# A change to a kernel

A Trainium2 kernel in raw Bass. Each change is traced through the code before it is run; then its result is given, and at the end why.

## The inputs

From the reference program:

~~~python
kernel_name = 'mk_conv_seq_d4_conv_nchw64_r4_4caf64'
~~~

The reference program's inputs, by name, type and shape:

~~~text
x: float32 [8, 16, 64, 64]
L0_conv_gn_w: float32 [16]
L0_conv_gn_b: float32 [16]
L0_conv_gate_w: float32 [16, 16]
L0_conv_gate_b: float32 [16]
L0_conv_upd_w: float32 [16, 16]
L0_conv_upd_b: float32 [16]
L1_conv_w1: float32 [96, 16]
L1_conv_g1: float32 [96]
L1_conv_b1: float32 [96]
L1_conv_m1: float32 [96]
L1_conv_v1: float32 [96]
L1_conv_wd: float32 [96, 1, 3, 3]
L1_conv_g2: float32 [96]
L1_conv_b2: float32 [96]
L1_conv_m2: float32 [96]
L1_conv_v2: float32 [96]
L1_conv_we: float32 [8, 16, 96]
L1_conv_g3: float32 [16]
L1_conv_b3: float32 [16]
L1_conv_m3: float32 [16]
L1_conv_v3: float32 [16]
L1_conv_wr: float32 [8, 16]
L1_conv_br: float32 [8]
L2_conv_w1: float32 [16, 16, 3, 3]
L2_conv_b1: float32 [16]
L2_conv_ow1: float32 [18, 16, 3, 3]
L2_conv_ob1: float32 [18]
L2_conv_g1: float32 [16]
L2_conv_be1: float32 [16]
L2_conv_w2: float32 [16, 16, 3, 3]
L2_conv_b2: float32 [16]
L2_conv_ow2: float32 [18, 16, 3, 3]
L2_conv_ob2: float32 [18]
L2_conv_g2: float32 [16]
L2_conv_be2: float32 [16]
L3_conv_centers1: float32 [16, 144]
L3_conv_gamma1: float32 [16]
L3_conv_beta1: float32 [16]
L3_conv_centers2: float32 [16, 144]
L3_conv_gamma2: float32 [16]
L3_conv_beta2: float32 [16]
~~~

## The kernel

This version passes the check below. Parts that the changes do not touch are left out, as marked.

~~~python
from contextlib import ExitStack
import numpy as np
import concourse.bass as bass
from concourse import mybir
F32 = mybir.dt.float32
I32 = mybir.dt.int32
BF16 = mybir.dt.bfloat16
ALU = mybir.AluOpType
ACT = mybir.ActivationFunctionType
AX = mybir.AxisListType
P = 128
B, C, H, W = 8, 16, 64, 64
N = H * W
CH = 512
NCH = N // CH
CR = CH // W
HID, NT = 96, B * 96 // P
E = 8
K = 9
PW = W + 2
PADN = PW * PW
XW = W + 4
XN = XW * XW
BLK = 16
BR = H // BLK
BPX = BR * W
HR = BR + 4
HB = HR * XW
OR = 6
OG, OLAST = H // OR, H % OR
OM = OR * 2 * K
OK = (OR + 2) * C
EPS = 1e-5
D2_EPS = 1e-12
REACH = 67
SPAN = REACH + 1
NG = 5
VEC = {}
# ... lines 39 to 44 left out
NVEC = sum(w for _, w in VEC.values())
WREP = {}
# ... lines 47 to 50 left out
NWREP = sum(w for _, w in WREP.values())
CONST = {}
# ... lines 53 to 55 left out
NCONST = sum(w for _, w in CONST.values())
# ... lines 57 to 59 left out
    def put(name, value):
        o, w = CONST[name]
        c[:, o:o + w] = value
# ... lines 63 to 74 left out
def build(nc, x, const, entries, vectors, weights, offset_weights, out):
    with ExitStack() as ctx:
        SIZE = 53200
        arena = ctx.enter_context(nc.sbuf_tensor("arena", [P, SIZE], F32))
        taken = [0]
        def place(width, at=None):
            if at is None:
                at = taken[0]
                taken[0] += width
            assert at + width <= SIZE, (at, width)
            return at
        def ap(at, dims, p0=0, pn=P):
            return bass.AP(arena, at + p0 * SIZE, [[SIZE, pn]] + [list(d) for d in dims])
        def cols(at, n, p0=0, pn=P):
            return ap(at, [[1, n]], p0, pn)
        CON = place(NCONST)
        VE = place(NVEC)
        WR = place(NWREP)
        def con(name, i=0, n=None):
            o, w = CONST[name]
            return cols(CON + o + i, w if n is None else n)
        def vec(name, i=0, n=1, pn=P):
            o, _ = VEC[name]
            return cols(VE + o + i, n, 0, pn)
        SMALL = place(720)
        small_at = [SMALL]
        def small(n):
            small_at[0] += n
            assert small_at[0] <= SMALL + 720
            return small_at[0] - n
        MATS = place(2 * P + 2 * NT * P + K * P)
        W_GATE, W_UPD, W_HID = MATS, MATS + P, MATS + 2 * P
        W_OUT = W_HID + NT * P
        W_DIAG = W_OUT + NT * P
        W_SAMP = place(K * P, MATS)
        ZERO = place(CH // 2, W_SAMP + K * P)
        W_DT = [place(K * P, ZERO + CH // 2), MATS]
        W_OFF = place(3 * OM, W_DT[0] + K * P)
        assert W_OFF + 3 * OM <= MATS + 2 * P + 2 * NT * P + K * P
        BIG = taken[0]
        T_HID = [place(N) for _ in range(NT)]
        T_PAD = [place(PADN) for _ in range(4)]
        XIN = place(N)
        XA = T_PAD[0]
        XB = BIG
        GRP = BIG + C * HB
        GN_ = C * W
        OFFC = GRP
        YA = BIG
        OFFB = XA + XN
        XC = OFFB
        TXY = OFFB + 2 * K * BPX
        TROW = 3 * W
        TT = TXY + 6 * K * W
        TMP = TT + 3 * 9 * W
        ST = TMP + 3 * GN_
        YB = ST + 3 * GN_
        place(0, YB + GN_)
        PROJ = T_PAD[3] + PADN - 2 * CH
        xa_d = nc.dram_tensor("padded_image", [B, C, XN], F32, kind="Internal").ap()
        rows_d = nc.dram_tensor("padded_image_by_rows", [XW, C, B, XW], F32, kind="Internal").ap()
        off_d = nc.dram_tensor("offsets", [H, 2 * K, B, W], F32, kind="Internal").ap()
        y_d = nc.dram_tensor("sampled", [C, B * BLK, BPX], F32, kind="Internal").ap()
        flag_d = nc.dram_tensor("reach", [P, 2 * K], F32, kind="Internal").ap()
        psum = ctx.enter_context(nc.psum_tensor("psum", [P, 8, CH], F32))
        def ps(bank, off, n, pn=P):
            return psum[0:pn, bank, off:off + n]
        def ap_ps(bank, dims):
            return bass.AP(psum, bank * CH, [[8 * CH, P]] + [list(d) for d in dims])
        def sem(name):
            return ctx.enter_context(nc.semaphore(name))
        s_const, s_vec, s_wrep, s_x = sem("const_loaded"), sem("vec_loaded"), sem("weights_loaded"), sem("x_loaded")
        s_out = sem("out_stored")
        s_v, s_a, s_g = sem("vector_chain"), sem("scalar_chain"), sem("gpsimd_chain")
        s_stat, s_grp, s_var, s_std, s_coef = (sem("stats_ready"), sem("group_sums_ready"), sem("variance_ready"),
                                               sem("deviation_ready"), sem("coefficients_ready"))
        s_w0, s_w1, s_wo = sem("gate_weights_ready"), sem("hidden_weights_ready"), sem("out_weights_ready")
        s_hn = sem("normed_ready")
        s_gate, s_upd = sem("gate_products_ready"), sem("update_products_ready")
        s_g_act, s_blend = sem("gate_chunks_ready"), sem("update_chunks_ready")
        s_xsum, s_pool_w, s_route, s_rsig = (sem("layer0_ready"), sem("pooled_weights_ready"),
                                             sem("routing_logits_ready"), sem("routing_ready"))
        s_rl = sem("routing_biased")
        s_bn, s_bnstd = sem("bn_variance_ready"), sem("bn_deviation_ready")
        s_bnc = sem("bn_coefficients_ready")
        s_padz = sem("hidden_padding_cleared")
        s_c1, s_c1_free = sem("hidden_products_ready"), sem("hidden_banks_free")
# ... lines 162 to 167 left out
        s_prod, s_padd = sem("depthwise_products_by_scalar"), sem("depthwise_sums_by_gpsimd")
# ... lines 169 to 174 left out
        s_oc, s_oe = sem("offset_products_ready"), sem("offsets_written")
        s_xd, s_xb, s_od = sem("padded_image_stored"), sem("block_image_loaded"), sem("offsets_stored")
        s_ob = [sem("first_rows_offsets_loaded"), sem("other_rows_offsets_loaded")]
        s_am = sem("block_maxima_ready")
        s_fd, s_fb = sem("reach_stored"), sem("reach_loaded")
        s_tn, s_ab = sem("tents_ready"), sem("distances_to_neighbours_ready")
        s_t0, s_tg = sem("first_tent_products_ready"), sem("tent_products_by_gpsimd_ready")
        s_gv, s_gp = sem("vector_groups_ready"), sem("gpsimd_groups_ready")
        s_tr, s_st, s_cn = sem("samples_turned"), sem("turned_samples_copied"), sem("samples_contracted")
        s_acc, s_yb, s_ys, s_ya = (sem("row_accumulated"), sem("row_copied"), sem("row_stored"),
                                   sem("convolution_loaded"))
        s_rw, s_ro, s_rs, s_rp = (sem("far_weights_ready"), sem("far_offsets_spread"), sem("far_samples_ready"),
                                  sem("far_products_ready"))
        s_any, s_fc = sem("farthest_known"), sem("far_chain")
        s_gc = sem("gpsimd_products_ready")
        s_z = sem("zeros_ready")
        s_held = sem("held")
        s_nrm = sem("normed_relu_ready")
        s_dw3, s_cz = sem("distance_weights_ready"), sem("second_padding_cleared")
        s_sq, s_box = sem("squares_ready"), sem("box_sums_ready")
        s_dp, s_d2, s_dist = sem("distance_products_ready"), sem("squared_distances_ready"), sem("distances_ready")
        s_x3, s_fin, s_res = sem("second_input_ready"), sem("final_sums_ready"), sem("results_ready")
        AHEAD = 3
        STEPS = BR * K
        block = ctx.enter_context(nc.Block())
        ORDER = [0, 4, 5, 1, 2, 3]
        PADBUF = {0: 0, 4: 3, 5: 2, 1: 1, 2: 0, 3: 1}
        BY_VECTOR, BY_TENSOR, BY_GPSIMD = [0, 1, 2, 3], 4, 5
        HALF = N // 2
        PROD = T_HID[3]
        STAT, MV, GV, NC_ = small(6 * NCH), small(4), small(4), small(4)
        ROUT, ROUTL = small(NT * E), small(NT * E)
        KO = small(NT * C)
        BN = small(4 * NT)
        BV = small(2 * NT + 1)
        S3, B3 = small(1), small(1)
        WDS = small(NT * K)
        XS = small(1)
        FMAX = small(2 * K)
        COUNT = small(1)
        ENTRY = small(6)
        LAST = small(1)
        C2 = small(2)
        T0, T1, T2, T3, T4, T5 = T_HID
        FSEL, FW = GRP, GRP + P
        FO = FW + P
        FTY, FTX, FROW, FACC = (FO + (2 + i) * BPX for i in range(4))
        FALL = TXY
        FKEY = FALL + P * 2 * K
        FHIT = FKEY + K * BLK
        FATTR = FHIT + K * BLK
        FREACH = FATTR + 6 * K * BLK
        FNUMBER = FREACH + 2 * K * BLK
        FTAP = FNUMBER + K * BLK
        SQ3 = BIG
        HS3 = SQ3 + XN
        V3 = HS3 + PW * W
        D3 = V3 + N
        XP3 = D3 + N
        OUT3 = V3
        assert XP3 + XN <= XA and OFFB == XA + XN
        def xa_rows(ch):
            return ap(XA + (ch * CR + 2) * XW + 2, [[XW, CR], [1, W]])
        def pad_rows(buf, row, col):
            return ap(buf + row * PW + col, [[PW, CR], [1, W]])
        def loaded(eng, at, low, high):
            return eng.value_load(cols(at, 1, 0, 1).bitcast(I32), min_val=low, max_val=high)
        def neighbours(row, dx, j, i):
            return ap(XB + (j * XW + dx + i) + row * XW, [[HB, C], [1, W]])
        def tent(dx, m):
            return ap(TT + (dx * 9 + m) * W, [[0, C], [1, W]])
        def grp(dx, g):
            return ap(GRP + (dx * NG + g) * GN_, [[W, C], [1, W]])
        def tent_products(engine, s_):
            dy, dx = divmod(s_, 3)
            at = TXY + dy * 6 * TROW + dx * W
            return engine.tensor_tensor(ap(TT + dx * 9 * W, [[3 * W, 3], [W, 3], [1, W]]),
                                        ap(at, [[TROW, 3], [0, 3], [1, W]]),
                                        ap(at + 3 * TROW, [[0, 3], [TROW, 3], [1, W]]), ALU.mult)
        @block.sync
        def _(sp):
            sp.dma_start(cols(XIN, N), x.rearrange("b c h w -> (b c) (h w)")).then_inc(s_x, 16)
            sp.dma_start(cols(CON, NCONST), const).then_inc(s_const, 16)
            sp.dma_start(cols(VE, NVEC), vectors).then_inc(s_vec, 16)
            sp.dma_start(cols(WR, NWREP), weights).then_inc(s_wrep, 16)
            sp.sem_inc(s_ys, 16)
            for L in range(2):
                half = [(0, OG * 2 // 5), (OG * 2 // 5, OG)]
                for h, (ready, row, end) in enumerate(((NCH // 2, 0, H // 2 + 2), (NCH, H // 2 + 2, XW))):
                    sp.wait_ge(s_xa, NCH * L + ready)
                    for b in range(B):
                        sp.dma_start(rows_d[row:end, :, b, :].rearrange("h c x -> c h x"),
                                     ap(XA + row * XW, [[XW, end - row], [1, XW]], b * C, C)).then_inc(s_rd, 16)
                    if h == 0:
                        if L == 0:
# ... lines 270 to 272 left out
                    g0, g1 = half[h]
                    sp.dma_start(ap(XC + g0 * B * XW, [[B * XW, g1 - g0], [1, B * XW]], 0, OK),
                                 bass.AP(rows_d.tensor, (g0 * OR + 1) * C * B * XW,
                                         [[B * XW, OK], [OR * C * B * XW, g1 - g0], [1, B * XW]])
                                 ).then_inc(s_xc[h], 16)
                sp.dma_start(cols(XC + OG * B * XW, B * XW, 0, (OLAST + 2) * C),
                             bass.AP(rows_d.tensor, (OG * OR + 1) * C * B * XW,
                                     [[B * XW, (OLAST + 2) * C], [1, B * XW]])).then_inc(s_xc[1], 16)
                sp.dma_start(xa_d.rearrange("b c n -> (b c) n"), cols(XA, XN)).then_inc(s_xd, 16)
                sp.wait_ge(s_xd, 16 * (L + 1))
                for b in range(B):
# ... lines 284 to 298 left out
                with sp.Fori(0, BR - 1) as r:
                    sp.wait_ge(s_yb, r + (BR * L + 2))
                    sp.dma_start(y_d.rearrange("o p n -> p o n")[:, :, bass.ds(r * W, W)],
                                 ap(YB, [[W, C], [1, W]])).then_inc(s_ys, 16)
                sp.wait_ge(s_am, L + 1)
                sp.dma_start(flag_d, cols(FMAX, 2 * K)).then_inc(s_fd, 16)
                sp.wait_ge(s_fd, 16 * (L + 1))
                sp.wait_ge(s_gp, STEPS * (L + 1) + AHEAD)
                sp.dma_start(cols(FALL, P * 2 * K, 0, 1),
                             flag_d.rearrange("p k -> (p k)").unsqueeze(0)).then_inc(s_fb, 16)
                sp.dma_start(cols(FNUMBER, 5 * K * BLK, 0, 1),
                             entries.rearrange("k q -> (k q)").unsqueeze(0)).then_inc(s_fb, 16)
                sp.wait_ge(s_yb, BR * (L + 1) + 1)
                sp.dma_start(y_d.rearrange("o p n -> p o n")[:, :, (BR - 1) * W:BR * W],
                             ap(YB, [[W, C], [1, W]])).then_inc(s_ys, 16)
                sp.wait_ge(s_ys, 16 * BR * (L + 1) + 16)
                sp.dma_start(cols(YA, N),
                             y_d.rearrange("o (b q) n -> b o (q n)", b=B)).then_inc(s_ya, 16)
            for ch in range(NCH):
                sp.wait_ge(s_res, ch + 1)
                sp.dma_start(out.rearrange("b c h w -> (b c) (h w)")[:, ch * CH:(ch + 1) * CH],
                             cols(OUT3 + ch * CH, CH)).then_inc(s_out, 16)
            sp.wait_ge(s_out, 16 * NCH)
            sp.wait_ge(s_held, 2 * BR)
        @block.vector
        def _(dve):
            v = nc.vector
            count = [0]
            def link(ins):
                count[0] += 1
                ins.then_inc(s_v, 1)
                dve.wait_ge(s_v, count[0])
            def channel_stats(n, src, mask_cols, shift=None):
                for ch in range(NCH):
                    ins = v.bn_stats(cols(STAT + 6 * ch, 6), cols(src + ch * CH, CH))
                link(ins)
                link(v.bn_aggr(cols(MV, 2), cols(STAT, 6 * NCH)))
                if shift is not None:
                    link(v.tensor_tensor(cols(MV, 1), cols(MV, 1), shift, ALU.add))
                v.scalar_tensor_tensor(cols(MV + 1, 1), cols(MV, 1), cols(MV, 1), cols(MV + 1, 1), ALU.mult,
                                       ALU.add).then_inc(s_stat, 1)
            def norm_coefficients(n, count_, gamma, beta, shift=None):
                dve.wait_ge(s_grp, n + 1)
                link(v.tensor_scalar(cols(GV, 2), ps(0, 0, 2), 1.0 / count_, None, ALU.mult))
                link(v.tensor_tensor(cols(GV + 2, 1), cols(GV, 1), cols(GV, 1), ALU.mult))
                link(v.tensor_tensor(cols(GV + 2, 1), cols(GV + 1, 1), cols(GV + 2, 1), ALU.subtract))
                v.tensor_scalar(cols(GV + 2, 1), cols(GV + 2, 1), EPS, None, ALU.add).then_inc(s_var, 1)
                dve.wait_ge(s_std, n + 1)
                link(v.reciprocal(cols(NC_ + 2, 1), cols(GV + 3, 1)))
                link(v.tensor_tensor(cols(NC_, 1), cols(NC_ + 2, 1), gamma, ALU.mult))
                if shift is not None:
                    link(v.tensor_tensor(cols(GV, 1), cols(GV, 1), shift, ALU.subtract))
                link(v.tensor_tensor(cols(NC_ + 3, 1), cols(GV, 1), cols(NC_, 1), ALU.mult))
                v.tensor_tensor(cols(NC_ + 1, 1), beta, cols(NC_ + 3, 1), ALU.subtract).then_inc(s_coef, 1)
            dve.wait_ge(s_x, 16)
            channel_stats(0, XIN, None)
            dve.wait_ge(s_const, 16)
            dve.wait_ge(s_vec, 16)
            dve.wait_ge(s_wrep, 16)
            def by_image(at, name, width):
                o, _ = CONST["same_image"]
                return v.tensor_tensor(ap(at, [[width, B], [1, width]]),
                                       ap(WR + WREP[name][0], [[0, B], [1, width]]),
                                       ap(CON + o, [[C, B], [0, width]]), ALU.mult)
            by_image(W_GATE, "gate", C).then_inc(s_w0, 1)
            by_image(W_UPD, "upd", C).then_inc(s_w0, 1)
            norm_coefficients(0, 2, vec("gn_w"), vec("gn_b"))
            by_image(W_HID, "w1", HID).then_inc(s_w1, 1)
            v.tensor_scalar(cols(BV, NT), vec("v1", 0, NT), EPS, None, ALU.add)
            v.tensor_scalar(cols(BV + NT, NT), vec("v2", 0, NT), EPS, None, ALU.add)
            v.tensor_scalar(cols(BV + 2 * NT, 1), vec("v3"), EPS, None, ALU.add).then_inc(s_bn, 1)
            for ch in range(NCH):
                dve.wait_ge(s_g_act, ch + 1)
                link(v.tensor_scalar(cols(T3 + ch * CH, CH), cols(T1 + ch * CH, CH), -1.0, 1.0, ALU.mult, ALU.add))
                dve.wait_ge(s_upd, ch + 1)
                v.scalar_tensor_tensor(cols(T0 + ch * CH, CH), ps(4 + ch % 4, 0, CH), vec("upd_b"),
                                       cols(T3 + ch * CH, CH), ALU.add, ALU.mult).then_inc(s_blend, 1)
            dve.wait_ge(s_blend, NCH)
# ... lines 377 to 391 left out
            link(v.reciprocal(cols(BV, 2 * NT + 1), cols(BV, 2 * NT + 1)))
            link(v.tensor_tensor(cols(BN, NT), cols(BV, NT), vec("g1", 0, NT), ALU.mult))
            link(v.tensor_tensor(cols(BN + 2 * NT, NT), cols(BV + NT, NT), vec("g2", 0, NT), ALU.mult))
            link(v.tensor_tensor(cols(S3, 1), cols(BV + 2 * NT, 1), vec("g3"), ALU.mult))
            link(v.tensor_tensor(cols(BN + NT, NT), vec("m1", 0, NT), cols(BN, NT), ALU.mult))
            link(v.tensor_tensor(cols(BN + 3 * NT, NT), vec("m2", 0, NT), cols(BN + 2 * NT, NT), ALU.mult))
            link(v.tensor_tensor(cols(B3, 1), vec("m3"), cols(S3, 1), ALU.mult))
            link(v.tensor_tensor(cols(BN + NT, NT), vec("b1", 0, NT), cols(BN + NT, NT), ALU.subtract))
            link(v.tensor_tensor(cols(BN + 3 * NT, NT), vec("b2", 0, NT), cols(BN + 3 * NT, NT), ALU.subtract))
            link(v.tensor_tensor(cols(B3, 1), vec("b3"), cols(B3, 1), ALU.subtract))
            v.tensor_tensor(ap(WDS, [[K, NT], [1, K]]), ap(VE + VEC["wd"][0], [[K, NT], [1, K]]),
                            ap(BN + 2 * NT, [[1, NT], [0, K]]), ALU.mult).then_inc(s_bnc, 1)
            dve.wait_ge(s_bnc, 1)
            def diagonals(t):
                v.tensor_tensor(ap(W_DIAG, [[P, K], [1, P]]), ap(CON + CONST["ident"][0], [[0, K], [1, P]]),
                                ap(WDS + t * K, [[1, K], [0, P]]), ALU.mult).then_inc(s_diag, 1)
            diagonals(BY_TENSOR)
            dve.wait_ge(s_route, 1)
            v.scalar_tensor_tensor(ap(ROUTL, [[E, NT], [1, E]]), ap_ps(7, [[E, NT], [1, E]]), 1.0 / N,
                                   ap(VE + VEC["br"][0], [[0, NT], [1, E]]), ALU.mult, ALU.add).then_inc(s_rl, 1)
            dve.wait_ge(s_rsig, 1)
            def mix_experts():
                link(v.tensor_tensor(ap(W_OUT, [[E * C, NT], [C, E], [1, C]]),
                                     ap(WR + WREP["we"][0], [[E * C, NT], [C, E], [1, C]]),
                                     ap(ROUT, [[E, NT], [1, E], [0, C]]), ALU.mult))
                link(v.tensor_reduce(ap(KO, [[C, NT], [1, C]]), ap(W_OUT, [[E * C, NT], [1, C], [C, E]]), AX.X,
                                     ALU.add))
                link(v.memset(cols(W_OUT, NT * P), 0.0))
                for t in range(NT):
                    for p0 in range(0, P, 32):
                        b = (t * P + p0) // HID
                        ins = v.tensor_copy(ap(W_OUT + t * P + b * C, [[1, C]], p0, 32),
                                            ap(KO + t * C, [[1, C]], p0, 32))
                ins.then_inc(s_wo, 1)
            mix_experts()
            for t in BY_VECTOR:
                buf, dst = T_PAD[PADBUF[t]], T_HID[t]
                shifted = lambda dy, dx: ap(buf + dy * PW + dx, [[PW, H], [1, W]])
                full = ap(dst, [[W, H], [1, W]])
                dve.wait_ge(s_relu, NCH * (ORDER.index(t) + 1))
                if dst == PROD:
                    dve.wait_ge(s_padd, 2 * (K - 1))
                link(v.tensor_scalar(cols(buf, PADN), cols(buf, PADN), 6.0, None, ALU.min))
                link(v.tensor_scalar(full, shifted(0, 0), cols(WDS + t * K, 1), cols(BN + 3 * NT + t, 1),
                                     ALU.mult, ALU.add))
                for k in range(1, K):
                    link(v.scalar_tensor_tensor(full, shifted(k // 3, k % 3), cols(WDS + t * K + k, 1), full,
                                                ALU.mult, ALU.add))
                v.tensor_scalar(cols(dst, N), cols(dst, N), 0.0, 6.0, ALU.max, ALU.min).then_inc(s_dwv, 1)
            dve.wait_ge(s_dwv, len(BY_VECTOR))
            link(v.memset(cols(XA, XN), 0.0))
            for ch in range(NCH):
                dve.wait_ge(s_projn, ch + 1)
                v.tensor_tensor(xa_rows(ch), ap(PROJ + (ch % 2) * CH, [[W, CR], [1, W]]),
                                ap(XIN + ch * CH, [[W, CR], [1, W]]), ALU.add).then_inc(s_xa, 1)
            def sample_weights(L):
                if L == 0:
                    v.memset(cols(ZERO, CH // 2), 0.0).then_inc(s_z, 1)
                v.tensor_tensor(ap(W_SAMP, [[8, K * C], [1, 8]]),
                                ap(WR + WREP[f"sw{L}"][0], [[1, K * C], [0, 8]]),
                                ap(CON + CONST["px8"][0], [[0, K * C], [1, 8]]), ALU.mult).then_inc(s_sw, 1)
            def reach(L):
                dve.wait_ge(s_ob[1], 16 * B * (L + 1))
                v.tensor_reduce(cols(FMAX, 2 * K), ap(OFFB, [[W, 2 * K], [2 * K * W, BR], [1, W]]), AX.XY, ALU.max,
                                apply_absolute_value=True).then_inc(s_am, 1)
            def sample_row(L, r):
# ... lines 458 to 470 left out
                    def product(m, dst):
                        j, i = divmod(m, 3)
                        return v.tensor_tensor(dst, neighbours(r + dy, dx, j, i), tent(dx, m), ALU.mult)
# ... lines 474 to 485 left out
            ROW_LINKS = 3 * K
            def far_link(ins, last=False):
                ins.then_inc(s_fc, 1)
                if last:
                    dve.wait_ge(s_fc, dve.snap(far_chain) + 1)
                dve.reg_add(far_chain, far_chain, 1)
                if not last:
                    dve.wait_ge(s_fc, dve.snap(far_chain))
# ... lines 494 to 497 left out
            def far_block(L):
# ... lines 499 to 532 left out
                def tent_before_relu(dst, off, i):
                    far_link(v.tensor_scalar(cols(dst, BPX), cols(off, BPX), -1.0, step_at(i + 1), ALU.mult, ALU.add))
                    far_link(v.scalar_tensor_tensor(cols(dst, BPX), cols(off, BPX), step_at(i - 1), cols(dst, BPX),
                                                    ALU.subtract, ALU.min))
                far_link(v.memset(cols(FACC, BPX), 0.0), last=True)
                def row_of_neighbours(j, column_ranges):
                    tent_before_relu(FTY, FO, j)
                    far_link(v.tensor_scalar(cols(FTY, BPX), cols(FTY, BPX), 0.0, None, ALU.max))
                    far_link(v.memset(cols(FROW, BPX), 0.0), last=True)
                    for first, end in column_ranges:
                        with dve.Fori(first, end) as i:
                            tent_before_relu(FTX, FO + BPX, i)
                            at = (blk * BR + ky + j + (1 - SPAN)) * XW + kx + i + (1 - SPAN)
                            far_link(v.scalar_tensor_tensor(img(FTX), img(FTX), 0.0, ap(XA + at, [[XW, BR], [1, W]]),
                                                            ALU.max, ALU.mult))
                            far_link(v.tensor_tensor(cols(FROW, BPX), cols(FROW, BPX), cols(FTX, BPX), ALU.add),
                                     last=True)
                    far_link(v.tensor_tensor(cols(FROW, BPX), cols(FROW, BPX), cols(FTY, BPX), ALU.mult))
                    far_link(v.tensor_tensor(cols(FACC, BPX), cols(FACC, BPX), cols(FROW, BPX), ALU.add), last=True)
                with dve.If(far_y > 1):
                    for first, end in ((SPAN - far_y, SPAN - 1), (SPAN + 2, SPAN + far_y + 1)):
                        with dve.Fori(first, end) as j:
                            row_of_neighbours(j, [(SPAN - 1, SPAN + 2)])
                with dve.If(far_x > 1):
                    with dve.Fori(SPAN - far_y, SPAN + far_y + 1) as j:
                        row_of_neighbours(j, [(SPAN - far_x, SPAN - 1), (SPAN + 2, SPAN + far_x + 1)])
                dve.sem_inc(s_rs, 1)
                dve.wait_ge(s_rp, dve.snap(far_done))
                dve.wait_ge(s_ya, 16 * (L + 1))
                far_link(v.tensor_tensor(cols(YA + blk * BPX, BPX), cols(YA + blk * BPX, BPX), ps(1, 0, BPX),
                                         ALU.add), last=True)
            def far_samples(L):
                dve.wait_ge(s_fb, 32 * (L + 1))
                flat = lambda at: cols(at, K * BLK, 0, 1)
                both = cols(FREACH, 2 * K * BLK, 0, 1)
                link(v.tensor_reduce(ap(FREACH, [[BLK, 2 * K], [1, BLK]], 0, 1),
                                     ap(FALL, [[1, 2 * K], [2 * K, BLK], [2 * K * BLK, B]], 0, 1), AX.X, ALU.max))
                link(v.tensor_scalar(cols(FATTR, 2 * K * BLK, 0, 1), both, REACH - 1.0, None, ALU.min))
                link(v.scalar_tensor_tensor(both, both, 1.0, cols(FATTR, 2 * K * BLK, 0, 1), ALU.is_gt, ALU.mult))
                link(v.tensor_scalar(both, both, 1.0, None, ALU.add))
                link(v.tensor_tensor(flat(FHIT), flat(FREACH), flat(FREACH + K * BLK), ALU.max))
                link(v.tensor_scalar(flat(FHIT), flat(FHIT), 1.0, None, ALU.is_gt))
                link(v.tensor_reduce(cols(LAST, 1, 0, 1), flat(FHIT), AX.X, ALU.add))
                v.tensor_tensor(flat(FKEY), flat(FHIT), flat(FNUMBER), ALU.mult)
                v.tensor_copy(cols(COUNT, 1, 0, 1).bitcast(I32), cols(LAST, 1, 0, 1)).then_inc(s_any, 1)
                dve.wait_ge(s_any, L + 1)
                dve.wait_ge(s_acc, BR * (L + 1))
                many = loaded(dve, COUNT, 0, K * BLK)
                with dve.If(many > 0):
                    with dve.Fori(0, many):
                        far_block(L)
            def distance_weights(L):
                o = WR + WREP[f"dt{L}"][0]
                link(v.tensor_scalar(cols(o, K * C), cols(o, K * C), -2.0, None, ALU.mult))
                v.tensor_tensor(ap(W_DT[L], [[P, K], [C, B], [1, C]]), ap(o, [[C, K], [0, B], [1, C]]),
                                ap(CON + CONST["same_image"][0], [[0, K], [C, B], [0, C]]),
                                ALU.mult).then_inc(s_dw3, 1)
                link(v.tensor_tensor_reduce(cols(TMP, K * C), cols(WR + WREP[f"cn{L}"][0], K * C),
                                            cols(WR + WREP[f"cn{L}"][0], K * C), 1.0, 0.0, ALU.mult, ALU.add,
                                            cols(C2 + L, 1)))
            def layer2(L):
                sample_weights(L)
                dve.wait_ge(s_sw, L + 1)
                dve.wait_ge(s_xb, 16 * B * (L + 1))
                dve.wait_ge(s_od, 64 * (L + 1))
                with dve.Fori(0, BR) as r:
                    sample_row(L, r)
                count[0] = count[0] + BR * ROW_LINKS
                reach(L)
                if L == 1:
                    distance_weights(0)
                far_samples(L)
                dve.wait_ge(s_ya, 16 * (L + 1))
                channel_stats(1 + L, YA, None, vec(f"db{L}"))
                norm_coefficients(1 + L, C, vec(f"dg{L}"), vec(f"dbe{L}"), vec(f"db{L}"))
                for ch in range(NCH):
                    dve.wait_ge(s_nrm, NCH * L + ch + 1)
                    v.tensor_tensor(xa_rows(ch), xa_rows(ch), ap(YA + ch * CH, [[W, CR], [1, W]]),
                                    ALU.add).then_inc(s_xa, 1)
            v.sem_inc(s_gv, AHEAD)
            dve.wait_ge(s_proj, NCH)
            for L in range(2):
                layer2(L)
            def distance(L):
                src = XA if L == 0 else XP3
                dve.wait_ge(s_sq, L + 1)
                sq = lambda dx: ap(SQ3 + XW + 1 + dx, [[XW, PW], [1, W]])
                hs = ap(HS3, [[W, PW], [1, W]])
                link(v.tensor_tensor(hs, sq(0), sq(1), ALU.add))
# ... lines 622 to 645 left out
        def _(act):
            a = nc.scalar
            def deviation(n):
                act.wait_ge(s_var, n + 1)
                a.activation(cols(GV + 3, 1), cols(GV + 2, 1), ACT.Sqrt).then_inc(s_std, 1)
# ... lines 651 to 657 left out
            for ch in range(NCH):
                act.wait_ge(s_gate, ch + 1)
                a.activation(cols(T1 + ch * CH, CH), ps(ch % 4, 0, CH), ACT.Sigmoid,
                             bias=vec("gate_b")).then_inc(s_g_act, 1)
                a.activation(ap(T2 + ch * CR, [[1, CR], [H, W]]), ap_ps(ch % 4, [[W, CR], [1, W]]), ACT.Sigmoid,
                             bias=vec("gate_b")).then_inc(s_a, 1)
            act.wait_ge(s_rl, 1)
            a.activation(cols(ROUT, NT * E), cols(ROUTL, NT * E), ACT.Sigmoid).then_inc(s_rsig, 1)
            act.wait_ge(s_bnc, 1)
            act.wait_ge(s_padz, 1)
            def hidden(q):
                t = ORDER[q]
                if t == 2:
                    act.wait_ge(s_dwv, 1)
                if t == 3:
                    act.wait_ge(s_dwv, 2)
                for ch in range(NCH):
                    act.wait_ge(s_c1, NCH * q + ch + 1)
                    a.activation(pad_rows(T_PAD[PADBUF[t]], ch * CR + 1, 1), ap_ps(ch % 4, [[W, CR], [1, W]]),
                                 ACT.Relu, bias=cols(BN + NT + t, 1), scale=cols(BN + t, 1)).then_inc(s_relu, 1)
            def depthwise_relu(ch):
                act.wait_ge(s_dw, ch + 1)
                a.activation(cols(T_HID[BY_TENSOR] + ch * CH, CH), ps(4 + ch % 4, 0, CH), ACT.Relu,
                             bias=cols(BN + 3 * NT + BY_TENSOR, 1)).then_inc(s_dwa, 1)
            def products(k):
                t = BY_GPSIMD
                for h in range(2):
                    src = ap(T_PAD[PADBUF[t]] + (h * H // 2 + k // 3) * PW + k % 3, [[PW, H // 2], [1, W]])
                    if k == 0:
                        a.activation(ap(T_HID[t] + h * HALF, [[W, H // 2], [1, W]]), src, ACT.Identity,
                                     bias=cols(BN + 3 * NT + t, 1), scale=cols(WDS + t * K, 1)).then_inc(s_prod, 1)
                    else:
                        if k > 1:
                            act.wait_ge(s_padd, 2 * (k - 2) + h + 1)
                        a.activation(ap(PROD + h * HALF, [[W, H // 2], [1, W]]), src, ACT.Identity,
                                     scale=cols(WDS + t * K + k, 1)).then_inc(s_prod, 1)
# ... lines 694 to 709 left out
            def tents(L, r, dy):
                for i in range(3):
                    ins = a.activation(ap(TXY + (dy * 6 + i) * TROW, [[3 * TROW, 2], [1, TROW]]),
                                       ap(OFFB + dy * TROW + r * (2 * K * W), [[K * W, 2], [1, TROW]]), ACT.Abs,
                                       bias=cols(CON + CONST["steps"][0] + SPAN + 1 - i, 1))
                ins.then_inc(s_ab, 1)
                act.wait_ge(s_ab, r * 3 + (dy + 3 * BR * L + 1))
                planes = cols(TXY + dy * 6 * TROW, 6 * TROW)
                a.activation(planes, planes, ACT.Relu, bias=con("columns", 1, 1), scale=-1.0).then_inc(s_tn, 1)
            def finish_row(L, r, ahead):
                for s_ in range(K):
# ... lines 721 to 725 left out
                    if ahead and dx == 2:
                        act.wait_ge(s_tg, r * (K - 1) + ((K - 1) * BR * L + s_))
                        tents(L, r + 1, dy)
                act.wait_ge(s_acc, r + (BR * L + 1))
                act.wait_ge(s_ys, r * 16 + (16 * BR * L + 16))
                a.activation(ap(YB, [[1, 8], [W, C], [8, 8]]), ap_ps(6, [[P, 8], [8, C], [1, 8]]),
                             ACT.Copy).then_inc(s_yb, 1)
            a.sem_inc(s_st, AHEAD)
            a.sem_inc(s_oe, 2)
            a.sem_inc(s_yb, 1)
            for L in range(2):
                with act.Fori(0, OG // 2) as i:
                    for u in range(2):
                        act.wait_ge(s_oc, i * 2 + (u + 1 + (OG + 1) * L))
                        a.activation(ap(OFFC + u * CH + i * (2 * CH), [[1, CH]], 0, OM), ps(u, 0, CH, OM),
                                     ACT.Identity, bias=vec(f"ob{L}", 0, 1, OM)).then_inc(s_oe, 1)
                act.wait_ge(s_oc, (OG + 1) * (L + 1))
                a.activation(cols(OFFC + OG * CH, CH, 0, OLAST * 2 * K), ps(0, 0, CH, OLAST * 2 * K),
                             ACT.Identity, bias=vec(f"ob{L}", 0, 1, OLAST * 2 * K)).then_inc(s_oe, 1)
                act.wait_ge(s_ob[0], 16 * B * (L + 1))
                for dy in range(3):
# ... lines 747 to 756 left out
            for L in range(2):
                if L == 0:
                    act.wait_ge(s_xa, 3 * NCH)
                    a.activation(cols(SQ3, XN), cols(XA, XN), ACT.Square).then_inc(s_sq, 1)
                else:
                    act.wait_ge(s_x3, NCH)
                    a.activation(cols(SQ3, XN), cols(XP3, XN), ACT.Square).then_inc(s_sq, 1)
                for ch in range(NCH):
                    act.wait_ge(s_d2, NCH * L + ch + 1)
# ... lines 766 to 780 left out
        def _(pe):
            t_ = nc.tensor
            def group_sums(n, mask):
                pe.wait_ge(s_stat, n + 1)
                t_.matmul(ps(0, 0, 2), con(mask), cols(MV, 2), start=True, stop=True).then_inc(s_grp, 1)
            pe.wait_ge(s_const, 16)
            group_sums(0, "same_pair")
            pe.wait_ge(s_w0, 2)
# ... lines 789 to 809 left out
            def hidden(q):
                t = ORDER[q]
                for ch in range(NCH):
                    n = NCH * q + ch
                    if n >= 4:
                        pe.wait_ge(s_relu, n - 3)
                    t_.matmul(ps(ch % 4, 0, CH), cols(W_HID + t * P, P), cols(XIN + ch * CH, CH), start=True,
                              stop=True).then_inc(s_c1, 1)
            def depthwise(chunks):
                for ch in chunks:
                    if ch >= 4:
                        pe.wait_ge(s_dwa, ch - 3)
                    for k in range(K):
                        ins = t_.matmul(ps(4 + ch % 4, 0, CH), cols(W_DIAG + k * P, P),
                                        pad_rows(T_PAD[PADBUF[BY_TENSOR]], ch * CR + k // 3, k % 3),
                                        start=(k == 0), stop=(k == K - 1))
                    ins.then_inc(s_dw, 1)
# ... lines 827 to 834 left out
            hidden(5)
            pe.wait_ge(s_wo, 1)
            pe.wait_ge(s_relu, NCH * NT)
            pe.wait_ge(s_dwa, NCH)
            for t, done, count_ in ((0, s_dwv, 1), (1, s_dwv, 2), (2, s_dwv, 3), (BY_GPSIMD, s_hid, 1),
                                    (BY_TENSOR, s_hid, 2), (3, s_dwv, 4)):
                pe.wait_ge(done, count_)
                for ch in range(NCH):
                    ins = t_.matmul(ps(ch, 0, CH), cols(W_OUT + t * P, P), cols(T_HID[t] + ch * CH, CH),
# ... lines 844 to 851 left out
            for L in range(2):
                def offsets(bank, at, rows_):
                    kn, mn = (rows_ + 2) * C, rows_ * 2 * K
                    for dx in range(3):
                        ins = t_.matmul(ps(bank, 0, CH, mn), cols(W_OFF + dx * OM, mn, 0, kn),
                                        ap(XC + 1 + dx + at, [[XW, B], [1, W]], 0, kn), start=(dx == 0),
                                        stop=(dx == 2))
                    ins.then_inc(s_oc, 1)
# ... lines 860 to 870 left out
                with pe.Fori(0, BR) as r:
                    pe.wait_ge(s_yb, r + (BR * L + 1))
                    zeros = cols(ZERO, CH // 2).bitcast(BF16)
                    for h in range(2):
# ... lines 875 to 889 left out
                    def contract(s_):
                        dx = s_ % 3
                        step = r * K + (s_ + STEPS * L)
                        pe.wait_ge(s_st, step + 1 + AHEAD)
                        for i in range(8):
                            ins = t_.matmul(ps(6 + i // 4, (i % 4) * P, P), cols(ST + dx * GN_ + i * P, P),
                                            cols(W_SAMP + s_ * P, P), start=False, stop=False,
                                            skip_group_check=True)
                        ins.then_inc(s_cn, 1)
# ... lines 899 to 903 left out
                    for h in range(2):
                        ins = t_.matmul(ps(6 + h, 0, CH), zeros[:, 0:P], zeros, start=False, stop=True,
                                        skip_group_check=True)
                    ins.then_inc(s_acc, 1)
                def far_block():
                    pe.wait_ge(s_rw, pe.snap(far_done) + 1)
                    pe.reg_add(far_done, far_done, 1)
                    tap = loaded(pe, ENTRY, 0, K - 1)
                    for ax in range(2):
                        ins = t_.matmul(ps(0, ax * BPX, BPX), cols(FSEL, P),
                                        ap(OFFB + ax * K * W + tap * W, [[2 * K * W, BR], [1, W]]), start=(ax == 0),
                                        stop=True, skip_group_check=True)
                    ins.then_inc(s_ro, 1)
                    pe.wait_ge(s_rs, pe.snap(far_done))
                    t_.matmul(ps(1, 0, BPX), cols(FW, P), cols(FACC, BPX), start=True, stop=True).then_inc(s_rp, 1)
                pe.wait_ge(s_yb, BR * (L + 1) + 1)
                pe.wait_ge(s_any, L + 1)
                many = loaded(pe, COUNT, 0, K * BLK)
# ... lines 922 to 925 left out
            for L in range(2):
                src, arrived, base = (XA, s_xa, 2 * NCH) if L == 0 else (XP3, s_x3, 0)
                pe.wait_ge(s_dw3, L + 1)
                def taps(ch):
                    pe.wait_ge(arrived, base + min(ch + 2, NCH))
                    for k in range(K):
                        t_.matmul(ps(ch, 0, CH), cols(W_DT[L] + k * P, P),
                                  ap(src + (ch * CR + 1 + k // 3) * XW + 1 + k % 3, [[XW, CR], [1, W]]),
                                  start=(k == 0), stop=False)
                def window_squares(ch):
                    t_.matmul(ps(ch, 0, CH), con("same_image"), cols(V3 + ch * CH, CH), start=False,
                              stop=True).then_inc(s_dp, 1)
                LAG = 3
                for ch in range(NCH):
                    taps(ch)
                    if ch == LAG:
                        pe.wait_ge(s_box, L + 1)
                    if ch >= LAG:
                        window_squares(ch - LAG)
                for ch in range(NCH - LAG, NCH):
                    window_squares(ch)
                pe.wait_ge(s_d2, NCH * (L + 1))
                group_sums(3 + L, "same_channel")
        @block.gpsimd
        def _(pool):
            g = nc.gpsimd
            count = [0]
            def link(ins):
                count[0] += 1
                ins.then_inc(s_g, 1)
                pool.wait_ge(s_g, count[0])
            for buf in T_PAD[:3]:
                g.memset(cols(buf, PADN), 0.0)
            g.memset(cols(T_PAD[3], PADN), 0.0).then_inc(s_padz, 1)
            pool.wait_ge(s_padz, 1)
            for t in (BY_TENSOR, BY_GPSIMD):
                pool.wait_ge(s_relu, NCH * (ORDER.index(t) + 1))
                g.tensor_scalar(cols(T_PAD[PADBUF[t]], PADN), cols(T_PAD[PADBUF[t]], PADN), 6.0, None,
                                ALU.min).then_inc(s_clip_g, 1)
            for k in range(1, K):
                for h in range(2):
                    n = 2 * (k - 1) + h
                    half = cols(T_HID[BY_GPSIMD] + h * HALF, HALF)
                    pool.wait_ge(s_prod, 2 * k + h + 1)
                    if k > 1:
                        pool.wait_ge(s_padd, n - 1)
                    g.tensor_tensor(half, half, cols(PROD + h * HALF, HALF), ALU.add).then_inc(s_padd, 1)
            pool.wait_ge(s_padd, 2 * (K - 1))
            g.tensor_scalar(cols(T_HID[BY_GPSIMD], N), cols(T_HID[BY_GPSIMD], N), 0.0, 6.0, ALU.max,
                            ALU.min).then_inc(s_hid, 1)
            pool.wait_ge(s_dwa, NCH)
            g.tensor_scalar(cols(T_HID[BY_TENSOR], N), cols(T_HID[BY_TENSOR], N), 6.0, None,
                            ALU.min).then_inc(s_hid, 1)
            g.sem_inc(s_gp, AHEAD)
            for L in range(2):
                pool.wait_ge(s_xb, 16 * B * (L + 1))
                pool.wait_ge(s_od, 64 * (L + 1))
                with pool.Fori(0, BR) as r:
                    for s_ in range(K):
                        dy, dx = divmod(s_, 3)
                        step = r * K + (s_ + STEPS * L)
                        if s_ == 0:
                            pool.wait_ge(s_t0, r + (BR * L + 1))
                        else:
                            pool.wait_ge(s_tg, r * (K - 1) + ((K - 1) * BR * L + s_))
                        pool.wait_ge(s_tr, step + 1)
                        pool.wait_ge(s_gp, step + AHEAD)
                        if s_ < K - 1:
                            pool.wait_ge(s_gv, step + 2)
                            pool.wait_ge(s_tn, r * 3 + ((s_ + 1) // 3 + 3 * BR * L + 1))
                            tent_products(g, s_ + 1).then_inc(s_tg, 1)
                        else:
                            pool.sem_inc(s_held, 1)
                        t2 = ap(TMP + 2 * GN_, [[W, C], [1, W]])
                        for m, dst in ((6, grp(dx, 3)), (7, t2), (8, grp(dx, 4))):
                            ins = g.tensor_tensor(dst, neighbours(r + dy, dx, m // 3, m % 3), tent(dx, m),
                                                  ALU.mult)
                        ins.then_inc(s_gc, 1)
                        pool.wait_ge(s_gc, step + 1)
                        g.tensor_tensor(grp(dx, 3), grp(dx, 3), t2, ALU.add).then_inc(s_gp, 1)
            pool.wait_ge(s_xa, 3 * NCH)
            g.memset(cols(XP3, XN), 0.0).then_inc(s_cz, 1)
def layout(i):
    f = lambda a: np.ascontiguousarray(np.asarray(a), dtype=np.float32)
    vectors = np.zeros((P, NVEC), np.float32)
    weights = np.zeros((P, NWREP), np.float32)
    offset_weights = np.zeros((2, OK, 3 * OM), np.float32)
    def vec(name, value):
        o, w = VEC[name]
        vectors[:, o:o + w] = value.reshape(P, w)
    def wrep(name, value):
        o, w = WREP[name]
        weights[:, o:o + w] = value.reshape(P, w)
    per_channel = lambda a: np.tile(f(a), B)
# ... lines 1020 to 1026 left out
    by_tile = lambda a: np.tile(f(a), (B,) + (1,) * (f(a).ndim - 1)).reshape(NT, P, -1).transpose(1, 0, 2)
# ... lines 1028 to 1030 left out
    vec("br", np.tile(f(i["L1_conv_br"]), (P, 1)))
    for n in (0, 1):
        col = np.zeros(P, np.float32)
        col[:OM] = np.tile(f(i[f"L2_conv_ob{n + 1}"]).reshape(K, 2).T.reshape(-1), OR)
        vec(f"ob{n}", col)
    per_image = lambda a: np.tile(f(a), (B, 1))
# ... lines 1037 to 1054 left out
def kernel(**inputs):
# ... lines 1056 to 1062 left out
    args = [nc.dram_tensor(k, a.shape, F32, kind="ExternalInput").ap() for k, a in arrays.items()]
    args.append(nc.dram_tensor("out_0", (B, C, H, W), F32, kind="ExternalOutput").ap())
# ... lines 1065 to 1068 left out
~~~

## The check

Each version is built for the chip and then run in the instruction-level simulator with its race detector on. The run must end, and the outputs must be finite and agree with the reference within bounds. A version can fail by a data race, a semaphore race, a deadlock, NaN or inf, wrong values, a read of memory that it has not written, or a refusal by the build. The simulator fills memory that was never written with NaN and refuses most reads of bytes that still belong to an earlier tile.

## Change 1, to the kernel above

~~~diff
--- before.py
+++ after.py
@@ -13,6 +13,7 @@
 N = H * W
 CH = 512
 NCH = N // CH
+PIECE = N // 4
 CR = CH // W
 HID, NT = 96, B * 96 // P
 E = 8
@@ -143,12 +144,14 @@
             return bass.AP(psum, bank * CH, [[8 * CH, P]] + [list(d) for d in dims])
         def sem(name):
             return ctx.enter_context(nc.semaphore(name))
-        s_const, s_vec, s_wrep, s_x = sem("const_loaded"), sem("vec_loaded"), sem("weights_loaded"), sem("x_loaded")
+        s_const, s_vec, s_wrep = sem("const_loaded"), sem("vec_loaded"), sem("weights_loaded")
+        s_x = [sem(f"x_loaded_{i}") for i in range(4)]
         s_out = sem("out_stored")
         s_v, s_a, s_g = sem("vector_chain"), sem("scalar_chain"), sem("gpsimd_chain")
         s_stat, s_grp, s_var, s_std, s_coef = (sem("stats_ready"), sem("group_sums_ready"), sem("variance_ready"),
                                                sem("deviation_ready"), sem("coefficients_ready"))
         s_w0, s_w1, s_wo = sem("gate_weights_ready"), sem("hidden_weights_ready"), sem("out_weights_ready")
+        s_ko, s_woz = sem("experts_mixed"), sem("out_weights_cleared")
         s_hn = sem("normed_ready")
         s_gate, s_upd = sem("gate_products_ready"), sem("update_products_ready")
         s_g_act, s_blend = sem("gate_chunks_ready"), sem("update_chunks_ready")
@@ -181,8 +184,8 @@
         s_t0, s_tg = sem("first_tent_products_ready"), sem("tent_products_by_gpsimd_ready")
         s_gv, s_gp = sem("vector_groups_ready"), sem("gpsimd_groups_ready")
         s_tr, s_st, s_cn = sem("samples_turned"), sem("turned_samples_copied"), sem("samples_contracted")
-        s_acc, s_yb, s_ys, s_ya = (sem("row_accumulated"), sem("row_copied"), sem("row_stored"),
-                                   sem("convolution_loaded"))
+        s_acc, s_yb, s_ys = sem("row_accumulated"), sem("row_copied"), sem("row_stored")
+        s_ya = [sem(f"convolution_loaded_{i}") for i in range(4)]
         s_rw, s_ro, s_rs, s_rp = (sem("far_weights_ready"), sem("far_offsets_spread"), sem("far_samples_ready"),
                                   sem("far_products_ready"))
         s_any, s_fc = sem("farthest_known"), sem("far_chain")
@@ -253,7 +256,10 @@
                                         ap(at + 3 * TROW, [[0, 3], [TROW, 3], [1, W]]), ALU.mult)
         @block.sync
         def _(sp):
-            sp.dma_start(cols(XIN, N), x.rearrange("b c h w -> (b c) (h w)")).then_inc(s_x, 16)
+            for i in range(4):
+                sp.dma_start(cols(XIN + i * PIECE, PIECE),
+                             x.rearrange("b c h w -> (b c) (h w)")[:, i * PIECE:(i + 1) * PIECE]
+                             ).then_inc(s_x[i], 16)
             sp.dma_start(cols(CON, NCONST), const).then_inc(s_const, 16)
             sp.dma_start(cols(VE, NVEC), vectors).then_inc(s_vec, 16)
             sp.dma_start(cols(WR, NWREP), weights).then_inc(s_wrep, 16)
@@ -312,8 +318,10 @@
                 sp.dma_start(y_d.rearrange("o p n -> p o n")[:, :, (BR - 1) * W:BR * W],
                              ap(YB, [[W, C], [1, W]])).then_inc(s_ys, 16)
                 sp.wait_ge(s_ys, 16 * BR * (L + 1) + 16)
-                sp.dma_start(cols(YA, N),
-                             y_d.rearrange("o (b q) n -> b o (q n)", b=B)).then_inc(s_ya, 16)
+                for i in range(4):
+                    sp.dma_start(cols(YA + i * PIECE, PIECE),
+                                 y_d.rearrange("o (b q) n -> b o (q n)", b=B)[:, :, i * PIECE:(i + 1) * PIECE]
+                                 ).then_inc(s_ya[i], 16)
             for ch in range(NCH):
                 sp.wait_ge(s_res, ch + 1)
                 sp.dma_start(out.rearrange("b c h w -> (b c) (h w)")[:, ch * CH:(ch + 1) * CH],
@@ -328,8 +336,10 @@
                 count[0] += 1
                 ins.then_inc(s_v, 1)
                 dve.wait_ge(s_v, count[0])
-            def channel_stats(n, src, mask_cols, shift=None):
+            def channel_stats(src, arrived, count_, shift=None):
                 for ch in range(NCH):
+                    if ch % 2 == 0:
+                        dve.wait_ge(arrived[ch // 2], count_)
                     ins = v.bn_stats(cols(STAT + 6 * ch, 6), cols(src + ch * CH, CH))
                 link(ins)
                 link(v.bn_aggr(cols(MV, 2), cols(STAT, 6 * NCH)))
@@ -350,8 +360,7 @@
                     link(v.tensor_tensor(cols(GV, 1), cols(GV, 1), shift, ALU.subtract))
                 link(v.tensor_tensor(cols(NC_ + 3, 1), cols(GV, 1), cols(NC_, 1), ALU.mult))
                 v.tensor_tensor(cols(NC_ + 1, 1), beta, cols(NC_ + 3, 1), ALU.subtract).then_inc(s_coef, 1)
-            dve.wait_ge(s_x, 16)
-            channel_stats(0, XIN, None)
+            channel_stats(XIN, s_x, 16)
             dve.wait_ge(s_const, 16)
             dve.wait_ge(s_vec, 16)
             dve.wait_ge(s_wrep, 16)
@@ -414,15 +423,8 @@
                 link(v.tensor_tensor(ap(W_OUT, [[E * C, NT], [C, E], [1, C]]),
                                      ap(WR + WREP["we"][0], [[E * C, NT], [C, E], [1, C]]),
                                      ap(ROUT, [[E, NT], [1, E], [0, C]]), ALU.mult))
-                link(v.tensor_reduce(ap(KO, [[C, NT], [1, C]]), ap(W_OUT, [[E * C, NT], [1, C], [C, E]]), AX.X,
-                                     ALU.add))
-                link(v.memset(cols(W_OUT, NT * P), 0.0))
-                for t in range(NT):
-                    for p0 in range(0, P, 32):
-                        b = (t * P + p0) // HID
-                        ins = v.tensor_copy(ap(W_OUT + t * P + b * C, [[1, C]], p0, 32),
-                                            ap(KO + t * C, [[1, C]], p0, 32))
-                ins.then_inc(s_wo, 1)
+                v.tensor_reduce(ap(KO, [[C, NT], [1, C]]), ap(W_OUT, [[E * C, NT], [1, C], [C, E]]), AX.X,
+                                ALU.add).then_inc(s_ko, 1)
             mix_experts()
             for t in BY_VECTOR:
                 buf, dst = T_PAD[PADBUF[t]], T_HID[t]
@@ -439,7 +441,9 @@
                                                 ALU.mult, ALU.add))
                 v.tensor_scalar(cols(dst, N), cols(dst, N), 0.0, 6.0, ALU.max, ALU.min).then_inc(s_dwv, 1)
             dve.wait_ge(s_dwv, len(BY_VECTOR))
-            link(v.memset(cols(XA, XN), 0.0))
+            v.memset(cols(XA, 2 * XW + 2), 0.0)
+            v.memset(ap(XA + 3 * XW - 2, [[XW, H], [1, 4]]), 0.0)
+            link(v.memset(cols(XA + (H + 2) * XW + 2, XN - (H + 2) * XW - 2), 0.0))
             for ch in range(NCH):
                 dve.wait_ge(s_projn, ch + 1)
                 v.tensor_tensor(xa_rows(ch), ap(PROJ + (ch % 2) * CH, [[W, CR], [1, W]]),
@@ -558,7 +562,8 @@
                         row_of_neighbours(j, [(SPAN - far_x, SPAN - 1), (SPAN + 2, SPAN + far_x + 1)])
                 dve.sem_inc(s_rs, 1)
                 dve.wait_ge(s_rp, dve.snap(far_done))
-                dve.wait_ge(s_ya, 16 * (L + 1))
+                for i in range(4):
+                    dve.wait_ge(s_ya[i], 16 * (L + 1))
                 far_link(v.tensor_tensor(cols(YA + blk * BPX, BPX), cols(YA + blk * BPX, BPX), ps(1, 0, BPX),
                                          ALU.add), last=True)
             def far_samples(L):
@@ -602,8 +607,7 @@
                 if L == 1:
                     distance_weights(0)
                 far_samples(L)
-                dve.wait_ge(s_ya, 16 * (L + 1))
-                channel_stats(1 + L, YA, None, vec(f"db{L}"))
+                channel_stats(YA, s_ya, 16 * (L + 1), vec(f"db{L}"))
                 norm_coefficients(1 + L, C, vec(f"dg{L}"), vec(f"dbe{L}"), vec(f"db{L}"))
                 for ch in range(NCH):
                     dve.wait_ge(s_nrm, NCH * L + ch + 1)
@@ -935,7 +939,7 @@
                 def window_squares(ch):
                     t_.matmul(ps(ch, 0, CH), con("same_image"), cols(V3 + ch * CH, CH), start=False,
                               stop=True).then_inc(s_dp, 1)
-                LAG = 3
+                LAG = 4
                 for ch in range(NCH):
                     taps(ch)
                     if ch == LAG:
@@ -962,6 +966,15 @@
                 pool.wait_ge(s_relu, NCH * (ORDER.index(t) + 1))
                 g.tensor_scalar(cols(T_PAD[PADBUF[t]], PADN), cols(T_PAD[PADBUF[t]], PADN), 6.0, None,
                                 ALU.min).then_inc(s_clip_g, 1)
+            pool.wait_ge(s_ko, 1)
+            g.memset(cols(W_OUT, NT * P), 0.0).then_inc(s_woz, 1)
+            pool.wait_ge(s_woz, 1)
+            for t in range(NT):
+                for p0 in range(0, P, 32):
+                    b = (t * P + p0) // HID
+                    link(g.tensor_copy(ap(W_OUT + t * P + b * C, [[1, C]], p0, 32),
+                                       ap(KO + t * C, [[1, C]], p0, 32)))
+            g.sem_inc(s_wo, 1)
             for k in range(1, K):
                 for h in range(2):
                     n = 2 * (k - 1) + h
~~~

### Trace

1. Hunks in order.
 - `PIECE = N // 4` = 1024 columns.
 - `s_x` and `s_ya` become lists of four semaphores; `s_ko` and `s_woz` are new.
 - The load of x into XIN becomes four DMAs.
 - The load of `y_d` into YA becomes four DMAs.
 - `channel_stats` gets a new signature and waits per piece; its printed call for XIN follows.
 - `mix_experts` on Vector ends at the reduction into KO, incrementing `s_ko`.
 - The XA memset becomes three border memsets.
 - `far_block` waits on all four `s_ya`, and the YA call of `channel_stats` changes.
 - `LAG` goes from 3 to 4 on PE (banks 0 to 7, `s_box`, `s_dp`).
 - GpSimd now clears W_OUT and makes 24 copies from KO, chained by `s_g`, then increments `s_wo`.

2. XIN load. Piece i covers columns 1024i to 1024i+1023. In `channel_stats`, ch 0 waits `arrived[0]` at 16 and reads 0..511; ch 1 reads 512..1023. Ch 4 waits `arrived[2]` and reads 2048..2559. Ch 6 waits `arrived[3]`, and ch 7 ends at 4095. Each semaphore has one DMA in flight, so 16 means the whole piece landed. The Trainium skill's DMA page warns of two DMAs in flight sharing a semaphore, and that does not happen here. Printed later readers of XIN, such as `hidden` and the `xa_rows` add, come after `s_stat`, hence after all four waits.

3. YA load. `y_d` is [16, 128, 256]; `(q n)` merges 16 by 256 at strides 256 and 1, contiguous 4096, so slices of 1024 are four q each and in bounds. The issue follows `sp.wait_ge(s_ys, 16 * BR * (L + 1) + 16)`, unchanged. At L=0 the values reach 16, at L=1 they reach 32.
 Could L=1 increments meet an L=0 wait? The L=1 load needs `s_ys` at 144, which needs row stores, `s_yb`, `s_acc`, and so Vector's L=1 sampling. Vector enters that only after `channel_stats(YA, s_ya, 16, ...)` waited on all four. The same path orders the L=0 reads of `y_d` before the L=1 stores over it.

4. Far blocks. Vector adds `ps(1, 0, BPX)` to any YA block after `for i in range(4): dve.wait_ge(s_ya[i], 16 * (L + 1))`. A block may lie in any piece and all four are waited for. The four DMAs do not depend on far blocks: sync issues them after `s_yb` and `s_ys` of the last row and after `s_am`, which Vector sets in `reach` before `far_samples`. No cycle arises.

5. Signature. Printed calls are `channel_stats(XIN, s_x, 16)` and the YA call with `vec(f"db{L}")` as shift; both fit. The body does not use the old `n` or `mask_cols`. The rest of `distance` and parts of ACT are left out.

6. Expert mixing. Vector multiplies into W_OUT (linked), reduces W_OUT into KO (6 tiles by 16) and increments `s_ko`. GpSimd waits `s_ko` at 1, then memsets 768 columns, waits `s_woz` at 1, then copies. The memset follows the reduction's read of W_OUT and the copies follow KO's write. The operands are SBUF fp32, so GpSimd may access them.
 Indices: t=0, p0=96 gives b = 96//96 = 1; t=2, p0=64 gives 320//96 = 3; t=5, p0=96 gives 736//96 = 7, column 5·128+112..127, inside W_OUT.
 Does a later copy rely on an earlier one across Q7 cores? Each copy touches its own bytes, and each `link` waits `s_g` at 1, 2, ... 24. The GpSimd block is printed whole and has no other use of that chain. `g.sem_inc(s_wo, 1)` comes after the 24th wait, so PE's `pe.wait_ge(s_wo, 1)` sees finished writes.

7. Deadlock in the new position. GpSimd reaches `s_ko` after `s_relu` at 16 and 24. Those need PE products 0 to 23 and ACT; the printed PE wait for `s_wo` stands after `hidden(5)`. Vector reaches `s_ko` after `s_route` and `s_rsig`; ACT gives `s_rsig` before its hidden stage. None of these waits is on GpSimd's later adds. Vector's `s_padd` wait, for t=3, comes after `s_ko`. ACT's `products` waits on `s_padd` only for k > 1, and those sums follow GpSimd's copies. For t=2 and t=3 ACT waits `s_dwv` 1 and 2, which Vector gives without GpSimd's sums. The chain goes one way.

8. Reuse of W_OUT. It occupies MATS+1024..1791. `W_SAMP` (MATS..1151) and ZERO overlap that span. Vector writes them after `dve.wait_ge(s_proj, NCH)`, and those products follow `s_wo` on PE. GpSimd's writes are therefore ordered before Vector's overwrites although Vector no longer performs both.

9. XA borders. XW=68, XN=4624. The first memset covers 0..137: rows 0, 1 and row 2 columns 0, 1. The second starts at 3·68−2 = 202, row 2 column 66, four wide: row 2 columns 66, 67 and row 3 columns 0, 1. At i=31 it covers row 33 right and row 34 left; at i=63 row 65 right and row 66 columns 0, 1. The third starts at 66·68+2 = 4490, row 66 column 2, length 134, ending at 4623. Nothing of the frame is missed.
 Interior rows 2..65, columns 2..65 come from eight `xa_rows` adds of eight rows each. The first DMA half reads rows 0..33 after four chunks, which fill rows 2..33. The second reads 34..67 after eight.
 Can the first two memsets, not linked, be unfinished? Vector is a strict FIFO by the Trainium skill's TensorE page, and the third memset's wait follows both; the border bytes are also disjoint from the interior adds.
 Old data in T_PAD[0] and the head of T_PAD[1] was read by Vector's linked taps for t=0..3, with `dve.wait_ge(s_dwv, len(BY_VECTOR))` before the memsets.

10. LAG=4. At ch=4 PE runs taps(4) into bank 4, waits `s_box`, then adds squares for 0; at ch=7 squares for 3; the tail does 4..7. Eight `s_dp` increments in order, as before. Each open group has its own bank, so no group's start clears another's written bits.
 Does taps(4) wait on something behind `s_box`? It waits `arrived` at base+6: 22 for `s_xa`, 6 for `s_x3`. `s_box` follows `s_sq`, which needs 24 or 8 of the same semaphore. The extra wait is already implied.
 For L=1, taps in bank 4 follow `pe.wait_ge(s_d2, NCH * (L + 1))` of L=0, so Vector's reads of that bank have finished.

11. Weighing. The riskiest new access is GpSimd's rewriting of W_OUT between Vector's reduction and PE's projection; `s_ko`, the `s_g` chain and the late `g.sem_inc(s_wo, 1)` close it. The border coverage is exact, and the split loads have a semaphore each. The left-out lines could hold another use of `s_x`, `s_ya` or `channel_stats`, which stays a small residual risk. The forecast is that the version passes.

Verdict before the run: it passes the check (chance of passing: 91 in 100).

### Result

The version passed the check.

## Why change 1 passed

A near version failed with a data race:

~~~text
RaceCondition: Serialization hazard (Pool instruction with Q7 core 0 reading SBUF partitions 32-47 then Pool instruction with Q7 core 2 reading SBUF partitions 32-47): the earlier instruction is Pool instruction #34 and engine Pool is only synchronized with Pool instructions through #12 when the current instruction issues; two Q7 cores both reading, or both writing, the same 16 SBUF partitions at the same time can corrupt data and hang the Pool engine (seen on trn2 hardware). Make the Pool engine wait for the earlier instruction's completion before it issues the current one.
Earlier instruction:
[cut]
~~~

From that version to this one:

~~~diff
--- before.py
+++ after.py
@@ -973,7 +973,7 @@
                 for p0 in range(0, P, 32):
                     b = (t * P + p0) // HID
-                    ins = g.tensor_copy(ap(W_OUT + t * P + b * C, [[1, C]], p0, 32),
-                                        ap(KO + t * C, [[1, C]], p0, 32))
-            ins.then_inc(s_wo, 1)
+                    link(g.tensor_copy(ap(W_OUT + t * P + b * C, [[1, C]], p0, 32),
+                                       ap(KO + t * C, [[1, C]], p0, 32)))
+            g.sem_inc(s_wo, 1)
             for k in range(1, K):
                 for h in range(2):
~~~

It could most easily have broken where GpSimd goes from the 24 slice copies to full-width work. Q7 cores are counted from the operand's start partition (settled fact). A copy with `p0` = 32 therefore serves partitions 32-47 with core 0. An operand starting at partition 0 over all 128 serves them with core 2.

In the near version only the last copy signals, through `ins.then_inc(s_wo, 1)`, and Pool waits for no copy. The next engine instruction is `g.tensor_tensor(half, half, ...)`. Its first wait, `pool.wait_ge(s_prod, 2 * k + h + 1)`, concerns ScalarE. The message says "Q7 core 0 reading SBUF partitions 32-47 then" core 2 reading them. That is likely a `p0` = 32 copy followed by that add; the message does not name the pair. The two touch different columns, in what they read and what they write, so no byte dependency is involved. The rule, from the message, concerns two cores on the same 16 partitions.

Here `link(g.tensor_copy(...))` increments `s_g` and waits for each count, 1 to 24, so every copy is complete before the add issues. The earlier memset is waited for by `pool.wait_ge(s_woz, 1)`. `g.sem_inc(s_wo, 1)` follows the last wait, so PE reads W_OUT after all 24 copies.

The trace in hindsight. The forecast was right. Step 6 decided it: it found that `link` waits `s_g` from 1 to 24 before `s_wo`. It asked whether "a later copy" relies on "an earlier one", and looked at PE's read. It did not test the copies against the full-width add that follows, where cores 0 and 2 meet on partitions 32-47. The line it cites closes that too.



Step 8 relies on left-out lines for what raises `s_proj`, and step 10 for where `s_box` and `s_d2` are incremented. The pass settles, for the simulator, the doubt in step 11 about other uses of `s_x`, `s_ya` or `channel_stats`. The chip itself is not run.

To carry over. When partition-sliced copies move to GpSimd, compare start partitions with those of the next Pool instructions, even where they share no bytes. Check that Pool waits for the copies' completion before an instruction in which another Q7 core serves the same 16 partitions.
